# A change to a kernel

A Trainium2 kernel in raw Bass. Each change is traced through the code before it is run; then its result is given, and at the end why.

## The inputs

From the reference program:

~~~python
kernel_name = 'mk_flamingo_gated_d1_seqx_r8_3e94d3'
~~~

The reference program's inputs, by name, type and shape:

~~~text
x: float32 [8, 128, 128]
ctx_1024: float32 [8, 128, 128]
mask_BxS2_bk1: bool [8, 128]
mask_BxS2_bk0: bool [8, 128]
g_xattn: float32 [1]
g_ffn: float32 [1]
L0_ffn_Wfc_s: float32 [128, 512]
L0_ffn_bfc_s: float32 [512]
L0_ffn_Wproj_s: float32 [512, 128]
L0_ffn_bproj_s: float32 [128]
L0_ffn_Wr: float32 [128, 8]
L0_ffn_Wfc: float32 [8, 128, 512]
L0_ffn_bfc: float32 [8, 512]
L0_ffn_Wproj: float32 [8, 512, 128]
L0_ffn_bproj: float32 [8, 128]
~~~

## The kernel

This version passes the check below. Parts that the changes do not touch are left out, as marked.

~~~python
from contextlib import ExitStack
import concourse.bass as bass
from concourse import mybir
F32 = mybir.dt.float32
F32R = mybir.dt.float32r
BF16 = mybir.dt.bfloat16
U8 = mybir.dt.uint8
U32 = mybir.dt.uint32
ALU = mybir.AluOpType
ACT = mybir.ActivationFunctionType
AX_X = mybir.AxisListType.X
# ... lines 12 to 30 stand in the diff
    assert S == P and D == P and N == 512 and E % 2 == 0 and C == 4
    gates_dram = nc.dram_tensor("gates_scratch", (E, B * S), F32, kind="Internal").ap()
    with ExitStack() as ctx:
        def sb(name, shape, dt=F32):
            return ctx.enter_context(nc.sbuf_tensor(name, shape, dt))
        def sem(name):
            return ctx.enter_context(nc.semaphore(name))
        x_sb = sb("x_sb", [P, B, D])
# ... lines 39 to 41 left out
        xcT = sb("xcT", [P, B, S])
# ... lines 43 to 45 left out
        x2 = sb("x2", [P, B, D])
        x2n = sb("x2n", [P, B, D])
        tok_hi = sb("tok_hi", [P, HALVES, N], F32R)
        tok_lo = sb("tok_lo", [P, HALVES, N], F32R)
        stats = sb("stats", [P, B, 6])
        moments1 = sb("moments1", [P, B, 2])
# ... lines 52 to 57 stand in the diff
        smax = sb("smax", [P, B])
        neg_max = sb("neg_max", [P, B])
        denom = sb("denom", [P, B])
        inv_denom = sb("inv_denom", [P, B])
# ... lines 62 to 76 stand in the diff
        top_idx = sb("top_idx", [P, B, 8], U32)
        top_idx_f = sb("top_idx_f", [P, B, 2])
        logits_sb = sb("logits_sb", [P, B, E])
# ... lines 80 to 86 stand in the diff
        gatesT = sb("gatesT", [E, HALVES, N])
        raw = [sb(f"raw{s}", [P, 2 * HID]) for s in range(2)]
        fc_hi = [sb(f"fc_hi{s}", [P, HID], F32R) for s in range(2)]
        fc_lo = [sb(f"fc_lo{s}", [P, HID], F32R) for s in range(2)]
        pj_hi = [sb(f"pj_hi{s}", [P, HID], F32R) for s in range(2)]
        pj_lo = [sb(f"pj_lo{s}", [P, HID], F32R) for s in range(2)]
        bias = [sb(f"bias{s}", [P, C + 1]) for s in range(2)]
        gate_bc = [sb(f"gate_bc{s}", [P, HALVES * N]) for s in range(2)]
# ... lines 95 to 97 left out
        gated = sb("gated", [P, HALVES, N])
        acc = sb("acc", [P, HALVES, N])
        y = sb("y", [P, B, D])
        ps_h = [ctx.enter_context(nc.psum_tensor(f"ps_h{i}", [P, N], F32)) for i in range(4)]
        ps_o = [ctx.enter_context(nc.psum_tensor(f"ps_o{i}", [P, N], F32)) for i in range(HALVES)]
        ps_m = [ctx.enter_context(nc.psum_tensor(f"ps_m{i}", [P, N], F32)) for i in range(2)]
        ps_ctxT = [ps_m[0], ps_m[1]]
        ps_xcT = [ps_h[0], ps_h[1], ps_m[0]]
        ps_scores = [ps_o[0], ps_o[1], ps_m[1]]
        ps_probsT = [ps_h[2], ps_h[3], ps_o[0]]
        ps_att = [ps_h[0], ps_h[1], ps_o[1]]
        ps_tokT = [ps_h[2], ps_h[3], ps_m[0]]
        ps_logits = [ps_m[1][:, 0:BH * E], ps_m[0][:, 0:BH * E]]
# ... lines 111 to 118 stand in the diff
        ident_zero, ident_ready, consts_ready = sem("ident_zero"), sem("ident_ready"), sem("consts_ready")
        ones_ready, mask_f_ready, neg_ready, warm_ready = sem("ones_ready"), sem("mask_f_ready"), sem("neg_ready"), sem("warm_ready")
# ... lines 121 to 127 stand in the diff
        probsT_ps, probsT_ready, att_ps, x2_ready = sem("probsT_ps"), sem("probsT_ready"), sem("att_ps"), sem("x2_ready")
# ... lines 129 to 137 stand in the diff
        def some(t, batches):
            return t[:, batches.start:batches.stop, :].rearrange("p b d -> p (b d)")
        def columns(ps, batches):
            return ps[:, 0:len(batches) * P]
# ... lines 142 to 144 left out
        def at_least(eng, s, value):
            if not isinstance(value, int) or value > 0:
                eng.wait_ge(s, value)
        block = ctx.enter_context(nc.Block())
        @block.sync
        def _(sp):
            def weights(slot, n):
                sp.dma_start(raw[slot][:, :], w_all[bass.ds(n, 1), :, :].rearrange("n p w -> (n p) w")).then_inc(w_in[slot], 16)
# ... lines 153 to 183 stand in the diff
            sp.wait_ge(out_stored, 16 * 3)
        @block.tensor
        def _(pe):
            def transposes(ps, src, batches, ready):
                for j, b in enumerate(batches):
                    last = nc.tensor.transpose(ps[:, j * P:(j + 1) * P], src[:, b, :], ident[:, :])
                last.then_inc(ready, 1)
# ... lines 191 to 194 left out
            def scores(part):
                pe.wait_ge(ctxT_ready, PARTS[part].start // BH + 1)
                pe.wait_ge(xcT_ready, part + 1)
                for j, b in enumerate(PARTS[part]):
                    last = nc.tensor.matmul(ps_scores[part][:, j * P:(j + 1) * P], xcT[:, b, :], ctxT[:, b, :],
                                            start=False, stop=(j == len(PARTS[part]) - 1))
                last.then_inc(scores_ps, 1)
            def probs_transposed(part):
                pe.wait_ge(probs_ready, part + 1)
                transposes(ps_probsT[part], probs, PARTS[part], probsT_ps)
            def attention(part):
                pe.wait_ge(probsT_ready, part + 1)
                pe.wait_ge(v_ready, PARTS[part].start // BH + 1)
                for j, b in enumerate(PARTS[part]):
                    last = nc.tensor.matmul(ps_att[part][:, j * P:(j + 1) * P], probsT[:, b, :], v_masked[:, b, :],
                                            start=True, stop=True)
                last.then_inc(att_ps, 1)
            def tokens_transposed(part):
                pe.wait_ge(x2n_ready, part + 1)
# ... lines 214 to 220 stand in the diff
            pe.wait_ge(ones_ready, 1)
            pe.wait_ge(neg_ready, 1)
# ... lines 223 to 227 left out
            scores(0)
            scores(1)
            pe.wait_ge(xc_ready, 3)
# ... lines 231 to 243 stand in the diff
                return nc.tensor.matmul(ps, w_lo, m_hi, start=False, stop=stop)
            def first_product(slot, h, c, g):
                at_least(pe, gelu_done, g - 3)
# ... lines 247 to 256 stand in the diff
                    o = ps_logits[h][:, b * E:(b + 1) * E]
                    cols = slice(b * P, (b + 1) * P)
                    last = three_passes(o, tok_hi[:, h, cols], tok_lo[:, h, cols], wr_hi[:, :], wr_lo[:, :], True, True)
                last.then_inc(logits_ps, 1)
            def gates_transposed(h):
                pe.wait_ge(gates_ready, h + 1)
                for b in range(BH):
                    last = nc.tensor.transpose(ps_gatesT[h][0:E, b * P:(b + 1) * P], gates[:, h * BH + b, :], ident[:, :])
# ... lines 265 to 329 stand in the diff
            act.wait_ge(warm_ready, 1)
            nc.scalar.activation(warm[:, 1:2], warm[:, 0:1], ACT.Exp)
            act.wait_ge(key_row_in, 16)
            nc.scalar.activation(neg_row[:, :], key_words[:, :].bitcast(U8), ACT.Copy, bias=MASK_NEG,
# ... lines 334 to 344 stand in the diff
                    last = nc.scalar.activation(probs[:, b, :], ps_scores[part][:, j * P:(j + 1) * P], ACT.Exp,
                                                bias=neg_max[:, b:b + 1], scale=exp_scale[:, b:b + 1], accum_out=denom[:, b:b + 1])
                last.then_inc(probs_ready, 1)
            def probs_evacuated(part):
# ... lines 349 to 384 stand in the diff
            def chain(ins):
                steps[0] += 1
                ins.then_inc(dve_step, 1)
                dve.wait_ge(dve_step, steps[0])
            def variance(src, batches, moments, var, ready):
# ... lines 390 to 396 left out
                nc.vector.tensor_scalar(var[:, cols], moments[:, cols, 1], LN_EPS, None, ALU.add).then_inc(ready, 1)
# ... lines 398 to 409 left out
            def row_scales(part):
                cols = slice(PARTS[part].start, PARTS[part].stop)
                dve.wait_ge(probs_ready, part + 1)
                chain(nc.vector.reciprocal(inv_denom[:, cols], denom[:, cols]))
                chain(nc.vector.tensor_tensor(row_scale[:, cols], inv_denom[:, cols], q_scale[:, cols], ALU.mult))
            def residual(part):
                dve.wait_ge(att_ps, part + 1)
                for j, b in enumerate(PARTS[part]):
                    last = nc.vector.scalar_tensor_tensor(x2[:, b, :], ps_att[part][:, j * P:(j + 1) * P],
                                                          row_scale[:, b:b + 1], x_sb[:, b, :], ALU.mult, ALU.add)
                last.then_inc(x2_ready, 1)
            def normalise(part):
                dve.wait_ge(rstd2_ready, part + 1)
                for b in PARTS[part]:
                    last = nc.vector.tensor_scalar(x2n[:, b, :], x2[:, b, :], moments2[:, b, 0:1], rstd[:, 1, b:b + 1],
                                                   ALU.subtract, ALU.mult)
                last.then_inc(x2n_ready, 1)
            def split_tokens(part):
                dve.wait_ge(tok_hi_ready, part + 1)
                nc.vector.tensor_tensor(tokens(tok_lo, PARTS[part]), columns(ps_tokT[part], PARTS[part]),
                                        tokens(tok_hi, PARTS[part]).bitcast(F32), ALU.subtract).then_inc(tok_ready, 1)
            nc.vector.memset(warm[:, :], 0.0).then_inc(warm_ready, 1)
            nc.vector.memset(ones_row[:, :], 1.0).then_inc(ones_ready, 1)
            dve.wait_ge(x_in[0], 16)
# ... lines 434 to 441 stand in the diff
            chain(nc.vector.tensor_scalar(exp_scale[:, 0:BH], rstd[:, 0, 0:BH], SCALE, None, ALU.mult))
            centre(PARTS[2])
            largest_score(0)
            largest_score(1)
            dve.wait_ge(rstd1_ready, 2)
            chain(nc.vector.tensor_scalar(exp_scale[:, BH:B], rstd[:, 0, BH:B], SCALE, None, ALU.mult))
# ... lines 448 to 487 stand in the diff
                chain(nc.vector.tensor_copy(some(logits_sb, range(h * BH, (h + 1) * BH)), ps_logits[h]))
# ... lines 489 to 550 stand in the diff
            dve.wait_ge(y_part_ready, 1)
            for j in range(2):
                batches = range(BH + j * BH // 2, BH + (j + 1) * BH // 2)
                dve.wait_ge(y_ps, 3 + j)
                nc.vector.scalar_tensor_tensor(some(y, batches), ps_h[j][:, j * N // 2:(j + 1) * N // 2], g_tanh[:, 1:2],
                                               some(y, batches), ALU.mult, ALU.add).then_inc(y_ready, 1)
        @block.gpsimd
        def _(pool):
            nc.gpsimd.memset(ident[:, :], 0.0).then_inc(ident_zero, 1)
            pool.wait_ge(ident_zero, 1)
            nc.gpsimd.affine_select(out=ident[:, :], in_=ident[:, :], compare_op=ALU.not_equal, fill=1.0,
# ... lines 562 to 571 stand in the diff
                pool.wait_ge(ctx_ld[h], 16)
                nc.gpsimd.tensor_tensor(v_masked[:, cols, :], ctx_sb[:, cols, :],
                                        mask_f[:, B + h * BH:B + (h + 1) * BH].rearrange("p (b o) -> p b o", o=1).to_broadcast([P, BH, D]),
                                        ALU.mult).then_inc(v_ready, 1)
# ... lines 576 to 578 left out
            def split(hi, lo, src, number):
                nc.gpsimd.tensor_scalar(hi[:, :], src, 1.0, 1.0, ALU.mult, ALU.mult).then_inc(hi_split, 1)
                pool.wait_ge(hi_split, number)
                return nc.gpsimd.tensor_tensor(lo[:, :], src, hi[:, :].bitcast(F32), ALU.subtract)
            def split_fc(slot, loads, n):
                pool.wait_ge(w_in[slot], loads)
                nc.gpsimd.tensor_copy(bias[slot][:, 0:C], biasT[:, bass.ds((C + 1) * n, C)])
                split(fc_hi[slot], fc_lo[slot], raw[slot][:, 0:HID], 2 * n + 1).then_inc(fc_ready, 1)
# ... lines 587 to 634 stand in the diff
    import concourse.bacc as bacc
    from concourse.bass_utils import run_bass_kernel_spmd
    P = 128
    q_mask, k_mask = np.asarray(mask_BxS2_bk1), np.asarray(mask_BxS2_bk0)
    w_fc = np.concatenate([np.asarray(L0_ffn_Wfc_s)[None], np.asarray(L0_ffn_Wfc)])
    w_pj = np.concatenate([np.asarray(L0_ffn_Wproj_s)[None], np.asarray(L0_ffn_Wproj)])
    b_fc = np.concatenate([np.asarray(L0_ffn_bfc_s)[None], np.asarray(L0_ffn_bfc)])
    b_pj = np.concatenate([np.asarray(L0_ffn_bproj_s)[None], np.asarray(L0_ffn_bproj)])
# ... lines 643 to 657 stand in the diff
            for name, a in arrays.items()]
# ... lines 659 to 662 left out
~~~

## The check

Each version is built for the chip and then run in the instruction-level simulator with its race detector on. The run must end, and the outputs must be finite and agree with the reference within bounds. A version can fail by a data race, a semaphore race, a deadlock, NaN or inf, wrong values, a read of memory that it has not written, or a refusal by the build. The simulator fills memory that was never written with NaN and refuses most reads of bytes that still belong to an earlier tile.

## Change 1, to the kernel above

~~~diff
--- before.py
+++ after.py
@@ -12,19 +12,25 @@
 LN_EPS = 1e-5
 MASK_NEG = -(2.0 ** 100)
 RING = 8
-WARM_UP = 16
+WARM_UP = 7
 LAG = 3
-def flamingo_gated_moe(nc, x, ctx_in, mask_cols, key_row, gains, w_all, bias_cols, Wr, out):
+def flamingo_gated_moe(nc, x, ctx_in, key_row, per_partition, w_all, out):
     B, S, D = x.shape
     E = w_all.shape[0] - 1
+    EXPERTS = E + 1
     P = 128
     HID = w_all.shape[2] // 2
     HALVES = 2
     BH = B // HALVES
     N = BH * S
     C = HID // P
-    PAIR = 2 * HALVES * C
-    FIRST = HALVES * C
+    OF_EXPERT = HALVES * C
+    PAIR = 2 * OF_EXPERT
+    PEELED = PAIR
+    LOOPS = (E - 2) // 2
+    CHUNKS = OF_EXPERT * EXPERTS
+    UNITS = HALVES * EXPERTS
+    FIRST_UNITS = [(0, 0), (1, 0), (0, 1), (1, 1)]
     SCALE = float(D) ** -0.5
     PARTS = [range(0, BH // 2), range(BH // 2, BH), range(BH, B)]
     HALF_PARTS = [2, 3]
@@ -52,6 +58,7 @@
         moments2 = sb("moments2", [P, B, 2])
         var_eps = sb("var_eps", [P, 2, B])
         rstd = sb("rstd", [P, 2, B])
+        minus_mean = sb("minus_mean", [P, BH])
         minus_half = sb("minus_half", [P, BH])
         exp_scale = sb("exp_scale", [P, B])
         warm = sb("warm", [P, 2])
@@ -62,15 +69,18 @@
         row_scale = sb("row_scale", [P, B])
         ident = sb("ident", [P, P])
         ones_row = sb("ones_row", [1, P], BF16)
-        mask_words = sb("mask_words", [P, 2 * B // 4], U32)
+        MASK_W = 2 * B // 4
+        BIAS_W = (E + 1) * (C + 1)
+        small = sb("small", [P, MASK_W + BIAS_W + E + 2], U32)
+        masks_u8 = small[:, 0:MASK_W].bitcast(U8)
+        biasT = small[:, MASK_W:MASK_W + BIAS_W].bitcast(F32)
+        wr_raw = small[:, MASK_W + BIAS_W:MASK_W + BIAS_W + E].bitcast(F32)
+        g_raw = small[:, MASK_W + BIAS_W + E:MASK_W + BIAS_W + E + 2].bitcast(F32)
         mask_f = sb("mask_f", [P, 2 * B])
         key_words = sb("key_words", [1, B * S // 4], U32)
         neg_row = sb("neg_row", [1, B * S], BF16)
         q_scale = sb("q_scale", [P, B])
-        g_raw = sb("g_raw", [P, 2])
         g_tanh = sb("g_tanh", [P, 2])
-        biasT = sb("biasT", [P, (E + 1) * (C + 1)])
-        wr_raw = sb("wr_raw", [P, E])
         wr_hi = sb("wr_hi", [P, E], F32R)
         wr_lo = sb("wr_lo", [P, E], F32R)
         top = sb("top", [P, B, 8])
@@ -80,7 +90,7 @@
         top_diff = sb("top_diff", [P, B])
         top_tanh = sb("top_tanh", [P, B])
         gate_top = sb("gate_top", [P, 2, B])
-        expert_id = sb("expert_id", [P, BH, E])
+        expert_id = sb("expert_id", [P, E])
         pick1 = sb("pick1", [P, B, E])
         pick2 = sb("pick2", [P, B, E])
         gates = sb("gates", [P, B, E])
@@ -111,8 +121,9 @@
         ps_gatesT = [ps_m[1], ps_m[0]]
         x_in = [sem(f"x_in{h}") for h in range(HALVES)]
         ctx_ld = [sem(f"ctx_ld{h}") for h in range(HALVES)]
-        masks_in, key_row_in, g_in, bias_in, wr_in = sem("masks_in"), sem("key_row_in"), sem("g_in"), sem("bias_in"), sem("wr_in")
+        key_row_in, small_in = sem("key_row_in"), sem("small_in")
         w_in = [sem(f"w_in{s}") for s in range(2)]
+        gate_first = sem("gate_first")
         gate_in = [sem(f"gate_in{s}") for s in range(2)]
         gates_stored = sem("gates_stored")
         out_stored = sem("out_stored")
@@ -121,7 +132,7 @@
         g_ready, wr_ready = sem("g_ready"), sem("wr_ready")
         var1_ready, rstd1_ready = sem("var1_ready"), sem("rstd1_ready")
         ctxT_ps, ctxT_ready, v_ready = sem("ctxT_ps"), sem("ctxT_ready"), sem("v_ready")
-        logits_ps, diff_ready, tanh_ready, gates_ready = sem("logits_ps"), sem("diff_ready"), sem("tanh_ready"), sem("gates_ready")
+        logits_ps, top_ready, index_ready, tanh_ready, picks_ready, gates_ready = sem("logits_ps"), sem("top_ready"), sem("index_ready"), sem("tanh_ready"), sem("picks_ready"), sem("gates_ready")
         gatesT_ps, gatesT_ready = sem("gatesT_ps"), sem("gatesT_ready")
         xc_ready, xcT_ps, xcT_ready = sem("xc_ready"), sem("xcT_ps"), sem("xcT_ready")
         scores_ps, neg_max_ready, probs_ready = sem("scores_ps"), sem("neg_max_ready"), sem("probs_ready")
@@ -129,9 +140,10 @@
         var2_ready, rstd2_ready, x2n_ready = sem("var2_ready"), sem("rstd2_ready"), sem("x2n_ready")
         tokT_ps, tok_hi_ready, tok_ready = sem("tokT_ps"), sem("tok_hi_ready"), sem("tok_ready")
         dve_step = sem("dve_step")
+        pool_step = sem("pool_step")
         hi_split, fc_ready, pj_ready = sem("hi_split"), sem("fc_ready"), sem("pj_ready")
         fc_done, gelu_done, hi_cast, lo_done, pj_done = sem("fc_done"), sem("gelu_done"), sem("hi_cast"), sem("lo_done"), sem("pj_done")
-        gated_done, acc_added, acc_last = sem("gated_done"), sem("acc_added"), sem("acc_last")
+        gated_done, acc_added = sem("gated_done"), sem("acc_added")
         y_ps, y_part_ready, y_ready = sem("y_ps"), sem("y_part_ready"), sem("y_ready")
         def half(t, h):
             return t[:, h * BH:(h + 1) * BH, :]
@@ -153,31 +165,36 @@
             def gate(slot, e):
                 row = gates_dram[bass.ds(e, 1), :]
                 sp.dma_start(gate_bc[slot][:, :], row.to_broadcast([P, B * S])).then_inc(gate_in[slot], 16)
-            for h in range(HALVES):
-                sp.dma_start(half(x_sb, h), x[h * BH:(h + 1) * BH, :, :].rearrange("b p d -> p b d")).then_inc(x_in[h], 16)
+            sp.dma_start(half(x_sb, 0), x[0:BH, :, :].rearrange("b p d -> p b d")).then_inc(x_in[0], 16)
+            sp.dma_start(small[:, :], per_partition).then_inc(small_in, 16)
+            sp.dma_start(half(x_sb, 1), x[BH:B, :, :].rearrange("b p d -> p b d")).then_inc(x_in[1], 16)
             weights(1, 0)
-            sp.dma_start(biasT[:, :], bias_cols).then_inc(bias_in, 16)
             weights(0, 1)
             sp.wait_ge(pj_ready, 1)
             weights(1, 2)
+            sp.wait_ge(pj_ready, 2)
+            weights(0, 3)
             for h in range(HALVES):
+                cols = slice(h * N, (h + 1) * N)
                 sp.wait_ge(gatesT_ready, h + 1)
-                sp.dma_start(gates_dram[:, h * N:(h + 1) * N], gatesT[:, h, :]).then_inc(gates_stored, 16)
-            sp.wait_ge(gates_stored, 16 * HALVES)
-            def expert_pair(it, more):
-                sp.wait_ge(gated_done, 4 * it + 1)
-                gate(0, 2 * it)
-                if more:
-                    sp.wait_ge(pj_ready, 2 * it + 2)
-                    weights(0, 2 * it + 3)
-                sp.wait_ge(gated_done, 4 * it + 2)
+                sp.dma_start(gates_dram[:, cols], gatesT[:, h, :]).then_inc(gates_stored, 16)
+                sp.wait_ge(gates_stored, 16 * (h + 1))
+                sp.dma_start(gate_bc[0][:, cols], gates_dram[0:1, cols].to_broadcast([P, N])).then_inc(gate_in[0] if h else gate_first, 16)
+            def expert_pair(it, last):
+                sp.wait_ge(gated_done, 4 * it + 3)
                 gate(1, 2 * it + 1)
-                if more:
-                    sp.wait_ge(pj_ready, 2 * it + 3)
-                    weights(1, 2 * it + 4)
-            with sp.Fori(0, E // 2 - 1) as it:
-                expert_pair(it, True)
-            expert_pair(E // 2 - 1, False)
+                sp.wait_ge(pj_ready, 2 * it + 3)
+                weights(1, 2 * it + 4)
+                sp.wait_ge(gated_done, 4 * it + 4)
+                gate(0, 2 * it + 2)
+                if not last:
+                    sp.wait_ge(pj_ready, 2 * it + 4)
+                    weights(0, 2 * it + 5)
+            with sp.Fori(0, LOOPS - 1) as it:
+                expert_pair(it, False)
+            expert_pair(LOOPS - 1, True)
+            sp.wait_ge(gated_done, UNITS - 2)
+            gate(1, E - 1)
             for n, (a, b) in enumerate([(0, BH), (BH, BH + BH // 2), (BH + BH // 2, B)]):
                 sp.wait_ge(y_ready, n + 1)
                 sp.dma_start(out[a:b, :, :].rearrange("b p d -> p b d"), y[:, a:b, :]).then_inc(out_stored, 16)
@@ -214,7 +231,7 @@
                 transposes(ps_tokT[part], x2n, PARTS[part], tokT_ps)
             pe.wait_ge(ident_ready, 1)
             for _ in range(WARM_UP):
-                nc.tensor.transpose(ps_h[3][:, 0:P], ident[:, :], ident[:, :])
+                nc.tensor.matmul(ps_h[3][:, 0:P], ident[:, :], ident[:, :], start=True, stop=True)
             for h in range(HALVES):
                 pe.wait_ge(ctx_ld[h], 16)
                 transposes(ps_ctxT[h], ctx_sb, range(h * BH, (h + 1) * BH), ctxT_ps)
@@ -231,13 +248,11 @@
             pe.wait_ge(ctxT_ready, 2)
             transposes(ps_xcT[2], xc, PARTS[2], xcT_ps)
             masked_keys(2)
-            scores(2)
             probs_transposed(0)
             probs_transposed(1)
             attention(0)
             attention(1)
-            probs_transposed(2)
-            attention(2)
+            scores(2)
             def three_passes(ps, w_hi, w_lo, m_hi, m_lo, start, stop):
                 nc.tensor.matmul(ps, w_hi, m_hi, start=start, stop=False)
                 nc.tensor.matmul(ps, w_hi, m_lo, start=False, stop=False)
@@ -247,10 +262,10 @@
                 cols = slice(c * P, (c + 1) * P)
                 three_passes(ps_h[c][:, :], fc_hi[slot][:, cols], fc_lo[slot][:, cols],
                              tok_hi[:, h, :], tok_lo[:, h, :], True, True).then_inc(fc_done, 1)
-            def second_product(slot, h, c, g, r):
+            def second_product(slot, bank, c, g, r):
                 pe.wait_ge(lo_done, g + 1)
                 cols = slice(c * P, (c + 1) * P)
-                three_passes(ps_o[h][:, :], pj_hi[slot][:, cols], pj_lo[slot][:, cols],
+                three_passes(ps_o[bank][:, :], pj_hi[slot][:, cols], pj_lo[slot][:, cols],
                              hid_hi[:, r, :], hid_lo[:, r, :], c == 0, c == C - 1).then_inc(pj_done, 1)
             def logits(h):
                 for b in range(BH):
@@ -265,65 +280,71 @@
                 last.then_inc(gatesT_ps, 1)
             tokens_transposed(0)
             tokens_transposed(1)
-            pe.wait_ge(fc_ready, 1)
-            for g in range(FIRST):
-                h, c = g // C, g % C
-                if c == 0:
+            probs_transposed(2)
+            for g in range(PEELED):
+                number, h = FIRST_UNITS[g // C]
+                if g % C == 0:
                     pe.wait_ge(tok_ready, HALF_PARTS[h])
+                    pe.wait_ge(fc_ready, number + 1)
                 if g == 0:
                     pe.wait_ge(x2_ready, 2)
-                first_product(1, h, c, g)
+                first_product((number + 1) % 2, h, g % C, g)
+                if g == 0:
+                    attention(2)
                 if g == 1:
-                    tokens_transposed(2)
-                if g == LAG:
-                    pe.wait_ge(pj_ready, 1)
-                if g == LAG + C:
-                    pe.wait_ge(x2_ready, 3)
-                if g >= LAG:
-                    second_product(1, (g - LAG) // C, (g - LAG) % C, g - LAG, (g - LAG) % RING)
-                if g == 3:
                     pe.wait_ge(wr_ready, 1)
                     logits(0)
-                if g == 4:
+                if g >= LAG:
+                    j = g - LAG
+                    number = FIRST_UNITS[j // C][0]
+                    if j % C == 0:
+                        pe.wait_ge(pj_ready, number + 1)
+                        pe.wait_ge(x2_ready, 3)
+                        at_least(pe, gated_done, j // C - 1)
+                    second_product((number + 1) % 2, j // C % 2, j % C, j, j % RING)
+                if g == 5:
+                    tokens_transposed(2)
+                if g == 6:
+                    gates_transposed(0)
+                if g == 8:
                     logits(1)
-                if g >= FIRST - HALVES:
-                    gates_transposed(g - FIRST + HALVES)
-            with pe.Fori(0, E // 2) as it:
-                for k in range(PAIR):
-                    g = PAIR * it + (FIRST + k)
-                    slot, h, c = k // FIRST, k // C % HALVES, k % C
-                    if k % FIRST == 0:
-                        pe.wait_ge(fc_ready, 2 * it + (2 + slot))
+                if g == 13:
+                    gates_transposed(1)
+            def expert_chunks(number, first_k, it, last_k):
+                for k in range(first_k, last_k):
+                    g = PAIR * it + (PEELED + k)
+                    slot, h, c = 1 - k // OF_EXPERT, k // C % HALVES, k % C
+                    if k % OF_EXPERT == 0:
+                        pe.wait_ge(fc_ready, number + (1 + k // OF_EXPERT))
                     first_product(slot, h, c, g)
                     j = k - LAG
-                    if j % FIRST == 0:
-                        pe.wait_ge(pj_ready, 2 * it + (2 + slot))
+                    if j % OF_EXPERT == 0:
+                        pe.wait_ge(pj_ready, number + (1 + j // OF_EXPERT))
                     if j % C == 0:
-                        pe.wait_ge(gated_done, 4 * it + (1 + j // C))
-                    second_product(j // FIRST % 2, j // C % HALVES, j % C, g - LAG, j % RING)
-            total = FIRST + PAIR * (E // 2)
-            for g in range(total - LAG, total):
+                        pe.wait_ge(gated_done, 4 * it + (3 + j // C))
+                    second_product(1 - j // OF_EXPERT if j >= 0 else 0, j // C % 2, j % C, g - LAG, j % RING)
+            with pe.Fori(0, LOOPS) as it:
+                expert_chunks(2 * it + 2, 0, it, PAIR)
+            expert_chunks(E, 0, LOOPS, OF_EXPERT)
+            for g in range(CHUNKS - LAG, CHUNKS):
                 second_product(1, 1, g % C, g, g % RING)
             def back(ps, src, cols, done):
                 for j in range(cols.start // P, cols.stop // P):
                     last = nc.tensor.transpose(ps[:, j * P:(j + 1) * P], src[:, j * P:(j + 1) * P], ident[:, :])
                 last.then_inc(done, 1)
             pe.wait_ge(gatesT_ready, HALVES)
-            pe.wait_ge(acc_added, 2 * E + 1)
+            pe.wait_ge(acc_added, UNITS - 1)
             back(ps_m[1], acc[:, 1, :], slice(0, N), y_ps)
-            pe.wait_ge(acc_added, 2 * E + 2)
+            pe.wait_ge(acc_added, UNITS)
             back(ps_m[0], acc[:, 0, :], slice(0, N), y_ps)
             for j in range(2):
-                pe.wait_ge(gated_done, 2 * E + 2 + j)
+                pe.wait_ge(gated_done, UNITS + j)
                 back(ps_h[j], gated[:, 1, :], slice(j * N // 2, (j + 1) * N // 2), y_ps)
         @block.scalar
         def _(act):
             act.dma_start(half(ctx_sb, 0), ctx_in[0:BH, :, :].rearrange("b p d -> p b d")).then_inc(ctx_ld[0], 16)
             act.dma_start(key_words[:, :], key_row).then_inc(key_row_in, 16)
             act.dma_start(half(ctx_sb, 1), ctx_in[BH:B, :, :].rearrange("b p d -> p b d")).then_inc(ctx_ld[1], 16)
-            act.dma_start(mask_words[:, :], mask_cols).then_inc(masks_in, 16)
-            act.dma_start(g_raw[:, :], gains.to_broadcast([P, 2])).then_inc(g_in, 16)
-            act.dma_start(wr_raw[:, :], Wr).then_inc(wr_in, 16)
             def evacuate(dst, ps, full, done):
                 act.wait_ge(full[0], full[1])
                 nc.scalar.activation(dst, ps, ACT.Copy).then_inc(done, 1)
@@ -334,11 +355,8 @@
                                  scale=-MASK_NEG).then_inc(neg_ready, 1)
             for h in range(HALVES):
                 evacuate(some(ctxT, range(h * BH, (h + 1) * BH)), ps_ctxT[h][:, :], (ctxT_ps, h + 1), ctxT_ready)
-            for part, batches in enumerate(PARTS):
-                evacuate(some(xcT, batches), columns(ps_xcT[part], batches), (xcT_ps, part + 1), xcT_ready)
-                if part == 1:
-                    act.wait_ge(g_in, 16)
-                    nc.scalar.activation(g_tanh[:, :], g_raw[:, :], ACT.Tanh).then_inc(g_ready, 1)
+            def scores_operand(part):
+                evacuate(some(xcT, PARTS[part]), columns(ps_xcT[part], PARTS[part]), (xcT_ps, part + 1), xcT_ready)
             def exponentials(part):
                 act.wait_ge(neg_max_ready, part + 1)
                 for j, b in enumerate(PARTS[part]):
@@ -349,36 +367,51 @@
                 evacuate(some(probsT, PARTS[part]), columns(ps_probsT[part], PARTS[part]), (probsT_ps, part + 1), probsT_ready)
             def tokens_rounded(part):
                 evacuate(tokens(tok_hi, PARTS[part]), columns(ps_tokT[part], PARTS[part]), (tokT_ps, part + 1), tok_hi_ready)
+            scores_operand(0)
+            scores_operand(1)
+            act.wait_ge(small_in, 16)
+            nc.scalar.activation(g_tanh[:, :], g_raw, ACT.Tanh).then_inc(g_ready, 1)
             exponentials(0)
             exponentials(1)
             probs_evacuated(0)
             probs_evacuated(1)
+            scores_operand(2)
             exponentials(2)
-            probs_evacuated(2)
-            nc.scalar.activation(warm[:, 1:2], warm[:, 0:1], ACT.Gelu_apprx_tanh)
             tokens_rounded(0)
             tokens_rounded(1)
-            def gelu(slot, h, c, g, r):
+            probs_evacuated(2)
+            def gelu(slot, c, g, r):
                 act.wait_ge(fc_done, g + 1)
                 at_least(act, pj_done, g - RING + 1)
                 if c % 2 == 0:
                     nc.scalar.activation(hid_hi[:, r, :], ps_h[c][:, :], ACT.Gelu_apprx_tanh, bias=bias[slot][:, c:c + 1])
                 nc.scalar.activation(hid[:, r, :], ps_h[c][:, :], ACT.Gelu_apprx_tanh,
                                      bias=bias[slot][:, c:c + 1]).then_inc(gelu_done, 1)
-            for g in range(FIRST):
-                gelu(1, g // C, g % C, g, g % RING)
-                if g == 1:
+            def gates_evacuated(h):
+                evacuate(gatesT[:, h, :], ps_gatesT[h][0:E, :], (gatesT_ps, h + 1), gatesT_ready)
+            def top_tanhs(h):
+                act.wait_ge(top_ready, h + 1)
+                cols = slice(h * BH, (h + 1) * BH)
+                nc.scalar.activation(top_tanh[:, cols], top_diff[:, cols], ACT.Tanh, scale=0.5).then_inc(tanh_ready, 1)
+            for g in range(PEELED):
+                number = FIRST_UNITS[g // C][0]
+                gelu((number + 1) % 2, g % C, g, g % RING)
+                if g == 3:
+                    top_tanhs(0)
+                if g == 5:
                     tokens_rounded(2)
-                if g >= FIRST - 3 and g < FIRST - 1:
-                    h = g - FIRST + 3
-                    act.wait_ge(diff_ready, h + 1)
-                    nc.scalar.activation(top_tanh[:, h * BH:(h + 1) * BH], top_diff[:, h * BH:(h + 1) * BH], ACT.Tanh,
-                                         scale=0.5).then_inc(tanh_ready, 1)
-            for h in range(HALVES):
-                evacuate(gatesT[:, h, :], ps_gatesT[h][0:E, :], (gatesT_ps, h + 1), gatesT_ready)
-            with act.Fori(0, E // 2) as it:
-                for k in range(PAIR):
-                    gelu(k // FIRST, k // C % HALVES, k % C, PAIR * it + (FIRST + k), k % RING)
+                if g == 6:
+                    gates_evacuated(0)
+                if g == 10:
+                    top_tanhs(1)
+                if g == 13:
+                    gates_evacuated(1)
+            def expert_chunks(it, last_k):
+                for k in range(last_k):
+                    gelu(1 - k // OF_EXPERT, k % C, PAIR * it + (PEELED + k), k % RING)
+            with act.Fori(0, LOOPS) as it:
+                expert_chunks(it, PAIR)
+            expert_chunks(LOOPS, OF_EXPERT)
         @block.vector
         def _(dve):
             steps = [0]
@@ -434,8 +467,8 @@
             variance(x_sb, range(0, BH), moments1, var_eps[:, 0, :], var1_ready)
             centre(PARTS[0])
             centre(PARTS[1])
-            dve.wait_ge(masks_in, 16)
-            nc.vector.tensor_copy(mask_f[:, :], mask_words[:, :].bitcast(U8)).then_inc(mask_f_ready, 1)
+            dve.wait_ge(small_in, 16)
+            nc.vector.tensor_copy(mask_f[:, :], masks_u8).then_inc(mask_f_ready, 1)
             dve.wait_ge(x_in[1], 16)
             variance(x_sb, range(BH, B), moments1, var_eps[:, 0, :], var1_ready)
             dve.wait_ge(rstd1_ready, 1)
@@ -448,40 +481,37 @@
             dve.wait_ge(g_ready, 1)
             dve.wait_ge(mask_f_ready, 1)
             chain(nc.vector.tensor_scalar(q_scale[:, :], mask_f[:, 0:B], g_tanh[:, 0:1], None, ALU.mult))
-            dve.wait_ge(wr_in, 16)
-            chain(nc.vector.tensor_copy(wr_hi[:, :], wr_raw[:, :]))
-            nc.vector.tensor_tensor(wr_lo[:, :], wr_raw[:, :], wr_hi[:, :].bitcast(F32), ALU.subtract).then_inc(wr_ready, 1)
-            largest_score(2)
+            chain(nc.vector.tensor_copy(wr_hi[:, :], wr_raw))
+            nc.vector.tensor_tensor(wr_lo[:, :], wr_raw, wr_hi[:, :].bitcast(F32), ALU.subtract).then_inc(wr_ready, 1)
             for part in range(2):
                 row_scales(part)
             for part in range(2):
                 residual(part)
                 dve.wait_ge(x2_ready, part + 1)
                 variance(x2, PARTS[part], moments2, var_eps[:, 1, :], var2_ready)
+            largest_score(2)
             normalise(0)
             normalise(1)
-            row_scales(2)
-            residual(2)
             split_tokens(0)
             split_tokens(1)
-            dve.wait_ge(x2_ready, 3)
-            variance(x2, PARTS[2], moments2, var_eps[:, 1, :], var2_ready)
-            normalise(2)
-            def lower_part(c, g, r):
+            def lower_part(c, g, casts, r):
                 dve.wait_ge(gelu_done, g + 1)
                 at_least(dve, pj_done, g - RING + 1)
                 if c % 2:
                     nc.vector.tensor_copy(hid_hi[:, r, :], hid[:, r, :]).then_inc(hi_cast, 1)
-                    dve.wait_ge(hi_cast, (g - c) // 2 + c // 2 + 1 if isinstance(g, int) else hi_count(g))
+                    dve.wait_ge(hi_cast, casts + 1)
                 nc.vector.tensor_tensor(hid_lo[:, r, :], hid[:, r, :], hid_hi[:, r, :].bitcast(F32),
                                         ALU.subtract).then_inc(lo_done, 1)
-            def gate_unit(slot, h, u, loads):
+            def gate_unit(slot, h, u, bank, loads, pieces=1, loaded=None):
                 dve.wait_ge(pj_done, 4 * u + 4)
                 if loads is not None:
-                    dve.wait_ge(gate_in[slot], loads)
+                    dve.wait_ge(loaded or gate_in[slot], loads)
                 at_least(dve, acc_added, u)
-                nc.vector.scalar_tensor_tensor(gated[:, h, :], ps_o[h][:, :], bias[slot][:, C:C + 1],
-                                               gate_bc[slot][:, h * N:(h + 1) * N], ALU.add, ALU.mult).then_inc(gated_done, 1)
+                for j in range(pieces):
+                    cols = slice(j * N // pieces, (j + 1) * N // pieces)
+                    nc.vector.scalar_tensor_tensor(gated[:, bank, cols], ps_o[bank][:, cols], bias[slot][:, C:C + 1],
+                                                   gate_bc[slot][:, h * N + cols.start:h * N + cols.stop],
+                                                   ALU.add, ALU.mult).then_inc(gated_done, 1)
             def top_two(h):
                 cols = slice(h * BH, (h + 1) * BH)
                 dve.wait_ge(logits_ps, h + 1)
@@ -489,62 +519,46 @@
                 for b in range(h * BH, (h + 1) * BH):
                     last = nc.vector.max(top[:, b, :], logits_sb[:, b, :])
                 chain(last)
-                nc.vector.tensor_tensor(top_diff[:, cols], top[:, cols, 0], top[:, cols, 1], ALU.subtract).then_inc(diff_ready, 1)
+                nc.vector.tensor_tensor(top_diff[:, cols], top[:, cols, 0], top[:, cols, 1], ALU.subtract).then_inc(top_ready, 1)
                 for b in range(h * BH, (h + 1) * BH):
                     last = nc.vector.max_index(top_idx[:, b, :], top[:, b, :], logits_sb[:, b, :])
                 chain(last)
-                chain(nc.vector.tensor_copy(top_idx_f[:, cols, :], top_idx[:, cols, 0:2]))
-                for pick, k in ((pick1, 0), (pick2, 1)):
-                    last = nc.vector.tensor_tensor(half(pick, h), expert_id[:, :, :],
-                                                   top_idx_f[:, cols, k:k + 1].to_broadcast([P, BH, E]), ALU.is_equal)
-                chain(last)
-            def route(h):
-                cols = slice(h * BH, (h + 1) * BH)
-                dve.wait_ge(tanh_ready, h + 1)
-                nc.vector.tensor_scalar(gate_top[:, 0, cols], top_tanh[:, cols], 0.5, 0.5, ALU.mult, ALU.add)
-                chain(nc.vector.tensor_scalar(gate_top[:, 1, cols], top_tanh[:, cols], -0.5, 0.5, ALU.mult, ALU.add))
-                for pick, k in ((pick1, 0), (pick2, 1)):
-                    last = nc.vector.tensor_tensor(half(pick, h), half(pick, h),
-                                                   gate_top[:, k, cols].rearrange("p (b o) -> p b o", o=1).to_broadcast([P, BH, E]),
-                                                   ALU.mult)
-                chain(last)
-                nc.vector.tensor_tensor(half(gates, h), half(pick1, h), half(pick2, h), ALU.add).then_inc(gates_ready, 1)
+                nc.vector.tensor_copy(top_idx_f[:, cols, :], top_idx[:, cols, 0:2]).then_inc(index_ready, 1)
             dve.wait_ge(consts_ready, 1)
-            for g in range(FIRST):
-                lower_part(g % C, g, g % RING)
-                if g == 1:
+            for g in range(PEELED):
+                lower_part(g % C, g, g // 2, g % RING)
+                if g == 0:
+                    row_scales(2)
+                    residual(2)
+                    dve.wait_ge(x2_ready, 3)
+                    variance(x2, PARTS[2], moments2, var_eps[:, 1, :], var2_ready)
+                if g == 2:
+                    top_two(0)
+                if g == 6:
                     split_tokens(2)
-                if g == 3:
-                    top_two(0)
-                if g == 4:
+                    gate_unit(1, 0, 0, 0, None)
+                if g == 9:
                     top_two(1)
-                if g == 5:
-                    route(0)
-                if g == 6:
-                    route(1)
-                    gate_unit(1, 0, 0, None)
-            with dve.Fori(0, E // 2) as it:
-                for k in range(PAIR):
-                    g = PAIR * it + (FIRST + k)
-                    def hi_count(_g, k=k):
-                        return PAIR // 2 * it + (FIRST // 2 + k // 2 + 1)
-                    lower_part(k % C, g, k % RING)
+                if g == 12:
+                    gate_unit(0, 0, 1, 1, 16, loaded=gate_first)
+                if g == 14:
+                    gate_unit(1, 1, 2, 0, None)
+            def expert_chunks(it, last_k):
+                for k in range(last_k):
+                    lower_part(k % C, PAIR * it + (PEELED + k), PAIR // 2 * it + (PEELED + k) // 2, k % RING)
                     if k % C == 2:
-                        j = k - LAG - (C - 1)
-                        slot, h = j // FIRST % 2, j // C % HALVES
-                        u = 4 * it + (FIRST // C + j // C)
-                        gate_unit(slot, h, u, 16 * it + (16 if slot == 0 else 16 if j >= 0 else 0) if j >= 0 else None)
+                        j = k - (C + 2)
+                        slot, h = (1 - j // OF_EXPERT, j // C % HALVES) if j >= 0 else (0, 1)
+                        loads = 16 * it + (32 if j >= 0 and slot == 0 else 16)
+                        gate_unit(slot, h, 4 * it + (4 + j // C), h, loads)
+            with dve.Fori(0, LOOPS) as it:
+                expert_chunks(it, PAIR)
+            expert_chunks(LOOPS, OF_EXPERT)
             half_1 = range(BH, B)
             dve.wait_ge(y_ps, 1)
             nc.vector.scalar_tensor_tensor(some(y, half_1), ps_m[1][:, :], g_tanh[:, 1:2], some(x2, half_1),
                                            ALU.mult, ALU.add).then_inc(y_part_ready, 1)
-            dve.wait_ge(pj_done, FIRST + PAIR * (E // 2))
-            dve.wait_ge(gate_in[1], 16 * (E // 2))
-            dve.wait_ge(acc_added, 2 * E + 1)
-            for j in range(2):
-                cols = slice(j * N // 2, (j + 1) * N // 2)
-                nc.vector.scalar_tensor_tensor(gated[:, 1, cols], ps_o[1][:, cols], bias[1][:, C:C + 1],
-                                               gate_bc[1][:, N + cols.start:N + cols.stop], ALU.add, ALU.mult).then_inc(gated_done, 1)
+            gate_unit(1, 1, UNITS - 1, 1, 16 * (LOOPS + 1), pieces=2)
             dve.wait_ge(y_ps, 2)
             nc.vector.scalar_tensor_tensor(some(y, range(0, BH)), ps_m[0][:, :], g_tanh[:, 1:2], some(x2, range(0, BH)),
                                            ALU.mult, ALU.add).then_inc(y_ready, 1)
@@ -562,10 +576,23 @@
                                     base=0, pattern=[[-1, P]], channel_multiplier=1).then_inc(ident_ready, 1)
             nc.gpsimd.memset(minus_half[:, :], -0.5).then_inc(ident_zero, 1)
             pool.wait_ge(ident_zero, 2)
+            for h in range(HALVES):
+                last = nc.gpsimd.memset(acc[:, h, :], 0.0)
+            last.then_inc(acc_added, 1)
+            nc.gpsimd.memset(gate_bc[1][:, :], 1.0)
+            for e in range(E):
+                last = nc.gpsimd.memset(expert_id[:, e:e + 1], float(e))
+            last.then_inc(consts_ready, 1)
+            steps = [0]
+            def chain(ins):
+                steps[0] += 1
+                ins.then_inc(pool_step, 1)
+                pool.wait_ge(pool_step, steps[0])
             def inverse_std(k, batches, var_ready, count, ready):
                 cols = slice(batches.start, batches.stop)
                 pool.wait_ge(var_ready, count)
-                nc.gpsimd.tensor_tensor(rstd[:, k, cols], var_eps[:, k, cols], minus_half[:, 0:len(batches)], ALU.pow).then_inc(ready, 1)
+                return nc.gpsimd.tensor_tensor(rstd[:, k, cols], var_eps[:, k, cols], minus_half[:, 0:len(batches)],
+                                               ALU.pow).then_inc(ready, 1)
             def masked_values(h):
                 cols = slice(h * BH, (h + 1) * BH)
                 pool.wait_ge(mask_f_ready, 1)
@@ -587,48 +614,78 @@
             def split_pj(slot, n):
                 nc.gpsimd.tensor_copy(bias[slot][:, C:C + 1], biasT[:, bass.ds((C + 1) * n + C, 1)])
                 split(pj_hi[slot], pj_lo[slot], raw[slot][:, HID:2 * HID], 2 * n + 2).then_inc(pj_ready, 1)
-            def add_unit(h, u):
+            def add_unit(h, u, bank):
                 pool.wait_ge(gated_done, u + 1)
-                at_least(pool, acc_added, u)
-                nc.gpsimd.tensor_tensor(acc[:, h, :], acc[:, h, :], gated[:, h, :], ALU.add).then_inc(acc_added, 1)
-            pool.wait_ge(bias_in, 16)
+                pool.wait_ge(acc_added, u + 1)
+                nc.gpsimd.tensor_tensor(acc[:, h, :], acc[:, h, :], gated[:, bank, :], ALU.add).then_inc(acc_added, 1)
+            def normalise(part):
+                batches = PARTS[part]
+                cols = slice(batches.start, batches.stop)
+                inverse_std(1, batches, var2_ready, part + 1, rstd2_ready)
+                chain(nc.gpsimd.tensor_scalar(minus_mean[:, :], moments2[:, cols, 0], -1.0, 1.0, ALU.mult, ALU.mult))
+                pool.wait_ge(rstd2_ready, part + 1)
+                for j, b in enumerate(batches):
+                    last = nc.gpsimd.tensor_scalar(x2n[:, b, :], x2[:, b, :], minus_mean[:, j:j + 1], rstd[:, 1, b:b + 1],
+                                                   ALU.add, ALU.mult)
+                last.then_inc(x2n_ready, 1)
+            def route(h):
+                cols = slice(h * BH, (h + 1) * BH)
+                pool.wait_ge(tanh_ready, h + 1)
+                pool.wait_ge(index_ready, h + 1)
+                nc.gpsimd.tensor_scalar(gate_top[:, 0, cols], top_tanh[:, cols], 0.5, 0.5, ALU.mult, ALU.add)
+                chain(nc.gpsimd.tensor_scalar(gate_top[:, 1, cols], top_tanh[:, cols], -0.5, 0.5, ALU.mult, ALU.add))
+                for b in range(h * BH, (h + 1) * BH):
+                    for k, pick in enumerate((pick1, pick2)):
+                        last = nc.gpsimd.tensor_scalar(pick[:, b, :], expert_id[:, :], top_idx_f[:, b, k:k + 1],
+                                                       gate_top[:, k, b:b + 1], ALU.is_equal, ALU.mult)
+                chain(last)
+                nc.gpsimd.tensor_tensor(half(gates, h), half(pick1, h), half(pick2, h), ALU.add).then_inc(gates_ready, 1)
+            pool.wait_ge(small_in, 16)
             split_fc(1, 16, 0)
             masked_values(1)
             inverse_std(1, PARTS[0], var2_ready, 1, rstd2_ready)
             inverse_std(1, PARTS[1], var2_ready, 2, rstd2_ready)
             split_pj(1, 0)
-            inverse_std(1, PARTS[2], var2_ready, 3, rstd2_ready)
-            nc.gpsimd.memset(gate_bc[1][:, :], 1.0)
-            for h in range(HALVES):
-                last = nc.gpsimd.memset(acc[:, h, :], 0.0)
-            last.then_inc(acc_added, 1)
-            for e in range(E):
-                last = nc.gpsimd.memset(expert_id[:, :, e:e + 1], float(e))
-            last.then_inc(consts_ready, 1)
             split_fc(0, 16, 1)
+            normalise(2)
+            route(0)
             split_pj(0, 1)
-            pool.wait_ge(acc_added, 1)
-            add_unit(0, 0)
-            def expert_pair(it, more):
-                pool.wait_ge(fc_done, PAIR * it + FIRST)
-                pool.wait_ge(gelu_done, PAIR * it + FIRST)
-                split_fc(1, 16 * it + 32, 2 * it + 2)
-                add_unit(1, 4 * it + 1)
-                pool.wait_ge(pj_done, PAIR * it + FIRST)
-                split_pj(1, 2 * it + 2)
-                add_unit(0, 4 * it + 2)
-                if more:
-                    pool.wait_ge(fc_done, PAIR * it + 2 * FIRST)
-                    pool.wait_ge(gelu_done, PAIR * it + 2 * FIRST)
-                    split_fc(0, 16 * it + 32, 2 * it + 3)
-                add_unit(1, 4 * it + 3)
-                if more:
-                    pool.wait_ge(pj_done, PAIR * it + 2 * FIRST)
-                    split_pj(0, 2 * it + 3)
-                add_unit(0, 4 * it + 4)
-            with pool.Fori(0, E // 2 - 1) as it:
-                expert_pair(it, True)
-            expert_pair(E // 2 - 1, False)
+            add_unit(0, 0, 0)
+            route(1)
+            pool.wait_ge(fc_done, 3 * C)
+            pool.wait_ge(gelu_done, 3 * C)
+            split_fc(1, 32, 2)
+            add_unit(0, 1, 1)
+            add_unit(1, 2, 0)
+            pool.wait_ge(pj_done, 3 * C)
+            split_pj(1, 2)
+            pool.wait_ge(fc_done, 4 * C)
+            pool.wait_ge(gelu_done, 4 * C)
+            split_fc(0, 32, 3)
+            add_unit(1, 3, 1)
+            pool.wait_ge(pj_done, 4 * C)
+            split_pj(0, 3)
+            def expert_pair(it, last):
+                add_unit(0, 4 * it + 4, 0)
+                pool.wait_ge(fc_done, PAIR * it + (PEELED + OF_EXPERT))
+                pool.wait_ge(gelu_done, PAIR * it + (PEELED + OF_EXPERT))
+                split_fc(1, 16 * it + 48, 2 * it + 4)
+                add_unit(1, 4 * it + 5, 1)
+                pool.wait_ge(pj_done, PAIR * it + (PEELED + OF_EXPERT))
+                split_pj(1, 2 * it + 4)
+                add_unit(0, 4 * it + 6, 0)
+                if not last:
+                    pool.wait_ge(fc_done, PAIR * it + (PEELED + PAIR))
+                    pool.wait_ge(gelu_done, PAIR * it + (PEELED + PAIR))
+                    split_fc(0, 16 * it + 48, 2 * it + 5)
+                add_unit(1, 4 * it + 7, 1)
+                if not last:
+                    pool.wait_ge(pj_done, PAIR * it + (PEELED + PAIR))
+                    split_pj(0, 2 * it + 5)
+            with pool.Fori(0, LOOPS - 1) as it:
+                expert_pair(it, False)
+            expert_pair(LOOPS - 1, True)
+            add_unit(0, UNITS - 2, 0)
 def kernel(x, ctx_1024, mask_BxS2_bk1, mask_BxS2_bk0, g_xattn, g_ffn, L0_ffn_Wfc_s, L0_ffn_bfc_s, L0_ffn_Wproj_s,
            L0_ffn_bproj_s, L0_ffn_Wr, L0_ffn_Wfc, L0_ffn_bfc, L0_ffn_Wproj, L0_ffn_bproj):
     import numpy as np
@@ -643,15 +700,19 @@
     n, hid, d = w_pj.shape
     w_pj = w_pj.reshape(n, hid // P, P, d).transpose(0, 2, 1, 3).reshape(n, P, hid)
     bias_cols = np.concatenate([b_fc.reshape(n, hid // P, P), b_pj[:, None, :]], axis=1).transpose(2, 0, 1)
+    words = np.uint32
+    per_partition = np.concatenate([
+        np.ascontiguousarray(np.concatenate([q_mask, k_mask]).T).view(words),
+        np.ascontiguousarray(bias_cols).reshape(P, -1).view(words),
+        np.ascontiguousarray(L0_ffn_Wr).view(words),
+        np.tile(np.concatenate([np.asarray(g_xattn), np.asarray(g_ffn)]), (P, 1)).view(words),
+    ], axis=1)
     arrays = {
         "x": np.ascontiguousarray(x),
         "ctx_in": np.ascontiguousarray(ctx_1024),
-        "mask_cols": np.ascontiguousarray(np.concatenate([q_mask, k_mask]).T).view(np.uint32),
-        "key_row": np.ascontiguousarray(k_mask).reshape(1, -1).view(np.uint32),
-        "gains": np.concatenate([np.asarray(g_xattn), np.asarray(g_ffn)])[None],
+        "key_row": np.ascontiguousarray(k_mask).reshape(1, -1).view(words),
+        "per_partition": per_partition,
         "w_all": np.ascontiguousarray(np.concatenate([w_fc, w_pj], axis=2)),
-        "bias_cols": np.ascontiguousarray(bias_cols).reshape(P, -1),
-        "Wr": np.ascontiguousarray(L0_ffn_Wr),
     }
     nc = bacc.Bacc("TRN2", target_bir_lowering=False, num_devices=1)
     args = [nc.dram_tensor(f"in_{name}", a.shape, mybir.dt.from_np(a.dtype), kind="ExternalInput").ap()
~~~

### Trace

1. Hunks in diff order.
 - Constants: `WARM_UP` 7, `OF_EXPERT`=8, `PAIR`=`PEELED`=16, `LOOPS`=(E-2)/2, `CHUNKS`=8(E+1), `UNITS`=2(E+1), `FIRST_UNITS`.
 - Buffers: `minus_mean`, and `small` with views `masks_u8`, `biasT`, `wr_raw`, `g_raw`. `expert_id` shrinks to [P, E].
 - Semaphores: `small_in`, `gate_first`, `top_ready`, `index_ready`, `pool_step`.
 - SP: new load order, half-row gate loads, new pair loop.
 - PE: matmul warm-up, `scores(2)`, `probs_transposed(2)` and `attention(2)` moved, four peeled units, banks by unit.
 - ACT: reordered evacuations and tanhs.
 - DVE: routing split, `gate_unit` takes a bank and pieces.
 - Pool: early memsets, `normalise(2)`, `route`, a new add schedule.
 - Host: one packed array.

2. Packed input. Widths are MASK_W + BIAS_W + E + 2 words, concatenated as masks, biases, Wr, gains, which is the order of the views. The keys x, ctx_in, key_row, per_partition, w_all match the new signature. Readers are the mask copy (DVE `small_in`), `g_tanh` (ACT `small_in`), `wr_raw` (DVE, later) and `biasT` (Pool `small_in`). All bytes are written before they are read. The added storage roughly replaces four tensors, so no space sum is needed.

3. PE early order. Warm-up writes `ps_h[3]` from `ident` after `ident_ready`. Does the late `scores(2)` cross something? Bank `ps_m[1]` holds `masked_keys(2)`, while the work between uses `ps_h[0..3]`, so no start flag clears it. `scores(2)` needs `xcT_ready` 3, and ACT's `scores_operand(2)` follows `probs_evacuated(1)`, which needs only `probs_transposed(1)`, earlier on PE. DVE's `largest_score(2)` follows residuals 0 and 1, fed by `attention(0)` and `attention(1)`, also earlier. No cycle.

4. `probs_transposed(2)` writes `ps_o[0]`, last read for scores part 0 and covered by `probs_ready`. `attention(2)` writes `ps_o[1]` after `probsT_ready` 3. ACT evacuates that after `tokens_rounded(1)`, and PE issues both token transposes first. Chunk 0 writes `ps_h[0]` only after `x2_ready` 2, so the attention output is consumed. The second product j=0 writes `ps_o[0]` after `x2_ready` 3.

5. Pool `normalise(2)`. `var2_ready` 3 comes from DVE after `x2_ready` 3, which orders `x2` and `moments2`. `minus_mean` is awaited through `chain`, `rstd` through `rstd2_ready`. Can `x2n_ready` be met by the wrong engine, since DVE posts 1 and 2 and Pool posts 3? DVE posts `var2_ready` 3 after `lower_part(0)`, which needs `gelu_done` 1, `fc_done` 1, `tok_ready` 2 and thus `x2n_ready` 2. Pool's increment is strictly later.

6. Peeled chain for half 0. PE runs `logits(0)` at g=1. Its bank `ps_m[1]` is free because `probs_transposed(2)` waited for `probs_ready` 3. DVE runs `top_two(0)` at g=2, ACT the tanh at g=3, Pool `route(0)` after `normalise(2)`, PE `gates_transposed(0)` at g=6. `pj_ready` 2 is wanted at g=7 (j=4), and Pool's `split_pj(0, 1)` follows `route(0)`, which needs nothing from g=7.

7. Half 1. PE transposes tokens at g=5 into `ps_m[0]`, ACT rounds at g=5, DVE splits at g=6, PE waits for `tok_ready` 3 at g=8 and then writes `logits(1)`. `top_two(1)` is at DVE g=9, the tanh at ACT g=10. Pool's `route(1)` waits behind `add_unit(0, 0, 0)`, which needs `gated_done` 1. DVE posts that at g=6 on `pj_done` 4, made by PE at g=6 before `gates_transposed(0)`. So g=13 can be reached.

8. Route operands. `tanh_ready` and `index_ready` cover `top_tanh` and `top_idx_f`. `expert_id` was memset on Pool long before, and `split` waits on later Pool completions in between. The Trainium skill's GPSIMD page warns that a core may run ahead of others; here each access stays in its own partitions. Both pointer scalars are fp32. `gates` is formed after the last pick is chained.

9. Second-product banks. Unit u uses bank u%2 and needs `gated_done` ≥ u-1. Peeled: `j // C - 1` gives 1 for u=2 and 2 for u=3. Loop: j=0 at it=0 waits 3 for u=4; j=12 waits 6 for u=7. For j<0 the slot is 0, the bank is -1%2=1 and r=-3%8=5=13%8, matching unit 3, expert 1. The tail j=4 waits 4·LOOPS+4=2E for unit 2E+1.

10. `gated` reuse and adds. `gate_unit` waits `acc_added` ≥ u, the initial 1 plus units 0 to u-2. Pool waits u+1, with units in order: 0,1,2,3, then four per pair up to 2E-1, then 2E. PE's waits of UNITS-1 and UNITS match. The last unit posts `gated_done` UNITS and UNITS+1, the two values PE awaits.

11. Gates. Row 0 half 0 uses `gate_first`, half 1 brings `gate_in[0]` to 16. Unit 3 waits 16, unit 6 waits 32, unit 7 (it=1, k=2) waits 32; unit 4 waits `gate_in[1]` 16. The last trip gives slot 0 16·LOOPS+16, its exact total, and slot 1 16(LOOPS+1), also exact. Reloads: slot 1 after `gated_done` 3 (units 0 and 2 read), slot 0 after 4 (units 1 and 3). The half-0 DRAM read overlaps only the half-1 store, on other columns; each read waits for its store's full count.

12. Weights. Slot 1 holds expert 0, used by chunks 0-3 and 8-11, hence `3 * C` for both fc and pj. Slot 0 holds expert 1, through chunk 15, hence `4 * C`. Is bias column C safe at `split_pj`? `add_unit(1, 2, 0)` and `add_unit(1, 3, 1)` precede, proving the reads ended. `hi_split` numbers run 1 to 8, then 9 at n=4. `w_in` counts 48 for n=4 and n=5. The last load is expert E from weights(1, 2·LOOPS+2). `raw[0]` is reloaded only after `pj_ready` 2.

13. Ring and casts. ACT and DVE wait `pj_done` ≥ g-7. The cast count is g//2+1 for odd g; in the loop 8·it+(16+k)//2+1, the same.

14. Cross-engine stall at the loop entry: Pool's `add_unit(1, 3, 1)` needs DVE k=2, chunk 18, which needs `fc_ready` 3, already posted. At it=1, unit 7 needs chunk 34 and `fc_ready` 5, posted before that add. SP's `gate(1, 3)` waits 7 and `pj_ready` 4, both reachable before unit 8.

15. Ending. PE's tail needs `lo_done` CHUNKS, posted before DVE waits on `y_ps` 1. `back` into `ps_h[0]` and `ps_h[1]` follows all gelus through `lo_done`. `ps_m` is free by `gatesT_ready` 2.

16. Lines 223 to 227 and 576 to 578 are left out; their transposes and first Pool calls are not judged. No printed line fails. The riskiest new access is the rewrite of slot 1's gate row and bias in the interleaved peel, closed by `sp.wait_ge(gated_done, 4 * it + 3)` and `add_unit(1, 2, 0)`. The forecast is a pass.

Verdict before the run: it passes the check (chance of passing: 82 in 100).

### Result

The version passed the check.

## Why change 1 passed

A near version failed with a semaphore race:

~~~text
SemaphoreRace: SP (I-68) increments semaphore 108:gate_in0 from 16 to 32 and is not ordered after DVE (I-1121)'s wait for it >= 16, which can be met by SP (I-64) (incremented it to 16) and also by this update: on hardware the wait may pass after either.
~~~

From that version to this one:

~~~diff
--- before.py
+++ after.py
@@ -124,4 +124,5 @@
         key_row_in, small_in = sem("key_row_in"), sem("small_in")
         w_in = [sem(f"w_in{s}") for s in range(2)]
+        gate_first = sem("gate_first")
         gate_in = [sem(f"gate_in{s}") for s in range(2)]
         gates_stored = sem("gates_stored")
@@ -179,5 +180,5 @@
                 sp.dma_start(gates_dram[:, cols], gatesT[:, h, :]).then_inc(gates_stored, 16)
                 sp.wait_ge(gates_stored, 16 * (h + 1))
-                sp.dma_start(gate_bc[0][:, cols], gates_dram[0:1, cols].to_broadcast([P, N])).then_inc(gate_in[0], 16)
+                sp.dma_start(gate_bc[0][:, cols], gates_dram[0:1, cols].to_broadcast([P, N])).then_inc(gate_in[0] if h else gate_first, 16)
             def expert_pair(it, last):
                 sp.wait_ge(gated_done, 4 * it + 3)
@@ -502,8 +503,8 @@
                 nc.vector.tensor_tensor(hid_lo[:, r, :], hid[:, r, :], hid_hi[:, r, :].bitcast(F32),
                                         ALU.subtract).then_inc(lo_done, 1)
-            def gate_unit(slot, h, u, bank, loads, pieces=1):
+            def gate_unit(slot, h, u, bank, loads, pieces=1, loaded=None):
                 dve.wait_ge(pj_done, 4 * u + 4)
                 if loads is not None:
-                    dve.wait_ge(gate_in[slot], loads)
+                    dve.wait_ge(loaded or gate_in[slot], loads)
                 at_least(dve, acc_added, u)
                 for j in range(pieces):
@@ -540,5 +541,5 @@
                     top_two(1)
                 if g == 12:
-                    gate_unit(0, 0, 1, 1, 16)
+                    gate_unit(0, 0, 1, 1, 16, loaded=gate_first)
                 if g == 14:
                     gate_unit(1, 1, 2, 0, None)
@@ -549,5 +550,5 @@
                         j = k - (C + 2)
                         slot, h = (1 - j // OF_EXPERT, j // C % HALVES) if j >= 0 else (0, 1)
-                        loads = 16 * it + (32 if j < 0 else 16 if slot else 48)
+                        loads = 16 * it + (32 if j >= 0 and slot == 0 else 16)
                         gate_unit(slot, h, 4 * it + (4 + j // C), h, loads)
             with dve.Fori(0, LOOPS) as it:
~~~

The easiest place to break is row 0 of the gates, which SP loads as two half-row DMAs into `gate_bc[0]`. SP waits for `gatesT_ready` and for its own store before the second load, but never for DVE's read of the first half.

The near version put both loads on `gate_in[0]`. Its message names SP (I-64), raising it to 16, SP (I-68), raising it from 16 to 32, and DVE (I-1121), waiting for 16. These are likely half 0, half 1 and unit 1. Nothing ordered the second increment after that wait or after the first increment.

Here `then_inc(gate_in[0] if h else gate_first, 16)` gives half 0 its own semaphore, and unit 1 waits with `loaded=gate_first`. `gate_first` has one increment. Half 1 takes `gate_in[0]` to 16, for which unit 3 waits. The next increment, by `gate(0, 2 * it + 2)`, follows `sp.wait_ge(gated_done, 4 * it + 4)`. At it=0 that is 4, posted after unit 3 has waited. Units 6 and 7 then wait for 32, and the next reload follows `gated_done` 8, that is, unit 7.

The message gives the rule. The Trainium skill's DMA page adds that two DMAs in flight on one semaphore can fill each other's count, so on a chip unit 1 could read stale gates (not run).

The trace in hindsight. The forecast was right. Step 11 comes nearest: it notes that half 0 uses `gate_first`, and its counts of 16 for unit 3 and 32 for units 6 and 7 recount correctly. It checks totals and reloads but never asks whether a different increment could meet unit 1's wait, the very fault of the near version. The reason for the pass is therefore only half stated, though its fact that slot 0 reloads after `gated_done` 4 supplies the ordering.

Step 3 places `masked_keys(2)` in `ps_m[1]` although its body is left out. The result settles for the checker the doubts on left-out lines in step 16; it settles nothing for a chip.

To carry over. When one load is split into several DMAs whose consumers wait separately, check for each wait that the next increment of that semaphore is ordered after it or after the increments that it counts; matching totals is not enough. If the issuing queue waits neither for the consumer nor for the earlier part's completion in between, check that the parts use separate semaphores.
